# A change to a kernel

A Trainium2 kernel in raw Bass. Each change is traced through the code before it is run; then its result is given, and at the end why.

## The inputs

The reference program's inputs, by name, type and shape:

~~~text
x: float32 [32, 32, 256]
itok_B_0_7: int32 [32]
fside_8xS_0: float32 [8, 32]
L0_cond_weights: float32 [8, 32, 32]
L0_ffn_gate_w: float32 [256, 768]
L0_ffn_up_w: float32 [256, 768]
L0_ffn_down_w: float32 [768, 256]
L0_ffn_gate_scale: float32 [768]
L0_ffn_up_scale: float32 [768]
L0_ffn_down_scale: float32 [256]
~~~

## The kernel

This version passes the check below.

~~~python
from contextlib import ExitStack
import concourse.bass as bass
from concourse import mybir
ALU = mybir.AluOpType
ACT = mybir.ActivationFunctionType
BF16 = mybir.dt.bfloat16
F32 = mybir.dt.float32
F32R = mybir.dt.float32r
I32 = mybir.dt.int32
U32 = mybir.dt.uint32
P = 128
def adaln_ffn(
    nc: bass.Bass,
    x: bass.AP,
    subjects: bass.AP,
    consts: bass.AP,
    weights: bass.AP,
    down_scale: bass.AP,
    out: bass.AP,
):
    B, C, T = out.shape
    D = C
    N = 8
    J = P // C
    G = B // J
    KC = T // P
    IC = weights.shape[0]
    HALVES = 2
    TOK = B * D // HALVES
    GH = G // HALVES
    GU = 2 * KC * P
    WCOL = GU + T
    STEPS = IC * HALVES
    LAG = 2
    SLOTS = 4
    BITS = 3
    PAIRS = N // 2
    EARLY = ((0, KC * P), (KC * P, GU), (GU, WCOL))
    LAST = 2
    LO_ROW = 32
    BR = LO_ROW + N
    WARM = (10, 2, 1)
    STEP = [(i, n) for i in range(IC - 3) for n in range(HALVES)] + [(i, n) for n in range(HALVES)
                                                                     for i in range(IC - 3, IC)]
    HALF_DONE = [max(s for s, (_, m) in enumerate(STEP) if m == n) for n in range(HALVES)]
    assert TOK == 512 and B * C == G * P and weights.shape[2] == WCOL
    EXPONENT = 0x7F800000
    HALF_MORE = 0x00400000
    LEAST = 1.5 * 2.0 ** -6
    SHIFT = 2.0 ** (23 - 3)
    BIAS = N * D
    SCALES = BIAS + D
    CONSTS = SCALES + 2 * IC
    FLAT = G
    out_rows = out.rearrange("(g j) c t -> (j c) g t", j=J)
    with ExitStack() as ctx:
        def sb(name, shape, dt=F32):
            return ctx.enter_context(nc.sbuf_tensor(name, shape, dt))
        def ps(name, shape):
            return ctx.enter_context(nc.psum_tensor(name, shape, F32))
        def sem(name):
            return ctx.enter_context(nc.semaphore(name))
        x_sb = sb("x_sb", [P, G, T])
        subj_i = sb("subj_i", [P, G + B], I32)
        const_in = sb("const_in", [P, CONSTS])
        cond_rep = const_in[:, 0:BIAS].rearrange("p (q e d) -> p q e d", e=2, d=D)
        bias_in = const_in[0:BR, BIAS:BIAS + D]
        scale_col = const_in[:, SCALES:CONSTS]
        down_sc = sb("down_sc", [P, T])
        w_in = sb("w_in", [P, IC, WCOL])
        w_big = sb("w_big", [P, IC, WCOL])
        w_q = sb("w_q", [P, IC, WCOL], F32R)
        bit_of = sb("bit_of", [P, BITS], I32)
        iota_p = sb("iota_p", [BR, 1])
        big_least = sb("big_least", [P, 1])
        warm = sb("warm", [P, TOK], BF16)
        ones_f = sb("ones_f", [BR, P])
        ones_r = sb("ones_r", [BR, P], F32R)
        pick_b = sb("pick_b", [BR, B])
        tree = sb("tree", [P, HALVES, PAIRS, GH, D])
        cond_bd = sb("cond_bd", [P, G, P])
        bias_r = sb("bias_r", [BR, D], F32R)
        bias_tok = sb("bias_tok", [BR, B, D], F32R)
        h_hi = sb("h_hi", [P, HALVES, KC, TOK], F32R)
        h_lo = sb("h_lo", [P, HALVES, KC, TOK], F32R)
        silu = sb("silu", [P, 2, TOK])
        fuse = sb("fuse", [P, SLOTS, TOK])
        f_hi = sb("f_hi", [P, SLOTS, TOK], F32R)
        f_lo = sb("f_lo", [P, SLOTS, TOK], F32R)
        y_sc = sb("y_sc", [P, G, T])
        res = sb("res", [P, G, T])
        acc = ps("acc", [P, 4, 512])
        gu = ps("gu", [P, 2, 2, 512])
        warm_ps = gu[:, 0, 0]
        bits_ps = gu[:, 1, 1, 0:BITS * G].bitcast(I32).rearrange("p (k g) -> p k g", g=G)
        subj_in = sem("subj_in")
        const_ld = sem("const_ld")
        down_sc_ld = sem("down_sc_ld")
        x_ld = [sem(f"x_ld{n}") for n in range(HALVES)]
        w_ld = [sem(f"w_ld{i}") for i in range(IC)]
        warm_set = sem("warm_set")
        iota_made = sem("iota_made")
        ones_set = sem("ones_set")
        least_set = sem("least_set")
        bit_set = sem("bit_set")
        bd_zeroed = sem("bd_zeroed")
        bits_made = sem("bits_made")
        bias_pick_made = sem("bias_pick_made")
        tree_even = [sem(f"tree_even{n}") for n in range(HALVES)]
        tree_level = [sem(f"tree_level{n}") for n in range(HALVES)]
        cond_placed = [sem(f"cond_placed{n}") for n in range(HALVES)]
        bias_hi_made = sem("bias_hi_made")
        bias_lo_made = sem("bias_lo_made")
        bias_placed = sem("bias_placed")
        ones_made = sem("ones_made")
        h_made = sem("h_made")
        h_hi_made = sem("h_hi_made")
        h_lo_made = sem("h_lo_made")
        quant_power = sem("quant_power")
        quant_big = sem("quant_big")
        quant_sum = sem("quant_sum")
        quant_done = sem("quant_done")
        early_power = sem("early_power")
        early_big = sem("early_big")
        early_sum = sem("early_sum")
        early_done = sem("early_done")
        gate_made = sem("gate_made")
        up_made = sem("up_made")
        silu_made = sem("silu_made")
        fuse_made = sem("fuse_made")
        f_hi_made = sem("f_hi_made")
        f_lo_first = sem("f_lo_first")
        f_lo_pool = sem("f_lo_pool")
        f_lo_last = sem("f_lo_last")
        down_made = sem("down_made")
        y_made = sem("y_made")
        y_scaled = sem("y_scaled")
        res_dve = sem("res_dve")
        res_pool = sem("res_pool")
        stored = sem("stored")
        block = ctx.enter_context(nc.Block())
        def lo_wait(eng, s):
            if s == 0:
                eng.wait_ge(f_lo_first, 1)
            else:
                eng.wait_ge(f_lo_pool, s)
        @block.sync
        def _(sp):
            def load_x(n):
                sp.dma_start(x_sb[:, n * GH:(n + 1) * GH], x[n]).then_inc(x_ld[n], 16)
            def load_w(i):
                sp.dma_start(w_in[:, i], weights[i]).then_inc(w_ld[i], 16)
            load_x(0)
            load_w(0)
            load_x(1)
            for i in range(1, IC):
                load_w(i)
            sp.dma_start(down_sc[:], down_scale.partition_broadcast(P)).then_inc(down_sc_ld, 16)
            for m0, m1, pool_tiles, dve_tiles in ((0, 2, 1, 1), (2, 4, 2, 2), (4, 5, 3, 2), (5, 7, 4, 3), (7, 8, 4, 4)):
                sp.wait_ge(res_pool, pool_tiles)
                sp.wait_ge(res_dve, dve_tiles)
                sp.dma_start(out_rows[:, m0:m1], res[:, m0:m1]).then_inc(stored, 16)
            sp.wait_ge(stored, 16 * 5)
        @block.scalar
        def _(act):
            act.dma_start(subj_i[:], subjects).then_inc(subj_in, 16)
            act.dma_start(const_in[:], consts).then_inc(const_ld, 16)
            def big(i):
                act.wait_ge(quant_power, i)
                nc.scalar.activation(w_big[:, i], w_big[:, i], ACT.Relu, bias=big_least[:],
                                     scale=SHIFT).then_inc(quant_big, 1)
            nc.scalar.preload_act_table(ACT.Silu)
            act.wait_ge(const_ld, 16)
            nc.scalar.copy(bias_r[:], bias_in).then_inc(bias_hi_made, 1)
            nc.scalar.copy(tree[:, 1], cond_rep[:, :, 0].unsqueeze(2).to_broadcast([P, PAIRS, GH, D])
                           ).then_inc(tree_even[1], 1)
            def place(n):
                groups = slice(n * GH, (n + 1) * GH)
                act.wait_ge(tree_level[n], BITS)
                for j in range(0, 2):
                    rows = slice(j * C, (j + 1) * C)
                    nc.scalar.copy(cond_bd[rows, groups, j * D:(j + 1) * D],
                                   tree[rows, n, 0]).then_inc(cond_placed[n], 1)
            act.wait_ge(bd_zeroed, 1)
            place(0)
            place(1)
            act.wait_ge(least_set, 1)
            for n in range(HALVES):
                for k in range(KC):
                    act.wait_ge(h_made, KC * n + k + 1)
                    nc.scalar.copy(h_hi[:, n, k], acc[:, KC * n + k]).then_inc(h_hi_made, 1)
                if n == 0:
                    big(1)
            def silu_of(s):
                act.wait_ge(gate_made, s + 1)
                if s >= 2:
                    act.wait_ge(fuse_made, s - 1)
                i = STEP[s][0]
                nc.scalar.activation(silu[:, s % 2], gu[:, s % 2, 0], ACT.Silu,
                                     scale=scale_col[:, i:i + 1]).then_inc(silu_made, 1)
            def round_of(s, cols, count):
                act.wait_ge(fuse_made, count)
                if s >= SLOTS:
                    act.wait_ge(down_made, s - SLOTS + 1)
                nc.scalar.copy(f_hi[:, s % SLOTS, cols], fuse[:, s % SLOTS, cols]).then_inc(f_hi_made, 1)
            for s in range(STEPS):
                silu_of(s)
                if s == 1:
                    big(2)
                elif s == 2:
                    big(3)
                elif s == 4:
                    big(4)
                elif s == 5:
                    big(5)
                if s < STEPS - 1:
                    round_of(s, slice(0, TOK), s + 1)
            for q in range(LAST):
                round_of(STEPS - 1, slice(q * TOK // LAST, (q + 1) * TOK // LAST), STEPS + q)
        @block.gpsimd
        def _(pool):
            nc.gpsimd.iota(iota_p[0:LO_ROW], [[0, 1]], base=0, channel_multiplier=1,
                           allow_small_or_imprecise_dtypes=True).then_inc(iota_made, 1)
            pool.wait_ge(iota_made, 1)
            nc.gpsimd.iota(iota_p[LO_ROW:BR], [[0, 1]], base=0, channel_multiplier=1,
                           allow_small_or_imprecise_dtypes=True).then_inc(iota_made, 1)
            pool.wait_ge(bias_hi_made, 1)
            nc.gpsimd.tensor_tensor(bias_r[LO_ROW:BR], bias_in[LO_ROW:BR], bias_r[LO_ROW:BR].bitcast(F32),
                                    ALU.subtract).then_inc(bias_lo_made, 1)
            pool.wait_ge(bias_pick_made, 1)
            pool.wait_ge(bias_lo_made, 1)
            for n in range(HALVES):
                batches = slice(n * TOK // D, (n + 1) * TOK // D)
                shape = [BR, TOK // D, D]
                nc.gpsimd.tensor_tensor(bias_tok[:, batches], pick_b[:, batches].unsqueeze(2).to_broadcast(shape),
                                        bias_r[:].bitcast(F32).unsqueeze(1).to_broadcast(shape),
                                        ALU.mult).then_inc(bias_placed, 1)
            for e, (lo, hi) in enumerate(EARLY):
                pool.wait_ge(early_big, 1 + (lo >= GU))
                nc.gpsimd.tensor_tensor(w_in[:, 0, lo:hi], w_in[:, 0, lo:hi], w_big[:, 0, lo:hi],
                                        ALU.add).then_inc(early_sum, 1)
                pool.wait_ge(early_sum, e + 1)
                nc.gpsimd.tensor_tensor(w_q[:, 0, lo:hi], w_in[:, 0, lo:hi], w_big[:, 0, lo:hi],
                                        ALU.subtract).then_inc(early_done, 1)
            for s in range(1, STEPS - 1):
                pool.wait_ge(f_hi_made, s + 1)
                if s >= SLOTS:
                    pool.wait_ge(down_made, s - SLOTS + 1)
                nc.gpsimd.tensor_tensor(f_lo[:, s % SLOTS], fuse[:, s % SLOTS],
                                        f_hi[:, s % SLOTS].bitcast(F32),
                                        ALU.subtract).then_inc(f_lo_pool, 1)
            for m, scaled in ((1, 1), (2, 2), (4, 3), (5, 4)):
                pool.wait_ge(x_ld[m // GH], 16)
                pool.wait_ge(y_scaled, scaled)
                nc.gpsimd.tensor_tensor(res[:, m], y_sc[:, m], x_sb[:, m], ALU.add).then_inc(res_pool, 1)
        @block.vector
        def _(dve):
            def power(i):
                dve.wait_ge(w_ld[i], 16)
                nc.vector.tensor_scalar(w_big[:, i].bitcast(U32), w_in[:, i].bitcast(U32), EXPONENT,
                                        HALF_MORE, ALU.bitwise_and, ALU.bitwise_or).then_inc(quant_power, 1)
            def early(e, lo, hi):
                dve.wait_ge(w_ld[0], 16)
                nc.vector.tensor_scalar(w_big[:, 0, lo:hi].bitcast(U32), w_in[:, 0, lo:hi].bitcast(U32),
                                        EXPONENT, HALF_MORE, ALU.bitwise_and, ALU.bitwise_or
                                        ).then_inc(early_power, 1)
                dve.wait_ge(early_power, e + 1)
                nc.vector.tensor_scalar(w_big[:, 0, lo:hi], w_big[:, 0, lo:hi], LEAST, SHIFT,
                                        ALU.max, ALU.mult).then_inc(early_big, 1)
            def add_big(i):
                dve.wait_ge(quant_big, i)
                nc.vector.scalar_tensor_tensor(w_in[:, i], w_big[:, i], LEAST * SHIFT,
                                               w_in[:, i], ALU.add, ALU.add).then_inc(quant_sum, 1)
            def take_big(i):
                dve.wait_ge(quant_sum, i)
                nc.vector.scalar_tensor_tensor(w_q[:, i], w_in[:, i], LEAST * SHIFT,
                                               w_big[:, i], ALU.subtract, ALU.subtract
                                               ).then_inc(quant_done, 1)
            nc.vector.memset(warm[:].bitcast(U32), 0).then_inc(warm_set, 1)
            nc.vector.memset(ones_f[:], 1.0).then_inc(ones_set, 1)
            nc.vector.memset(big_least[:], -LEAST * SHIFT).then_inc(least_set, 1)
            for k in range(BITS):
                nc.vector.memset(bit_of[:, k:k + 1], 1 << k).then_inc(bit_set, 1)
            nc.vector.memset(cond_bd[:], 0.0).then_inc(bd_zeroed, 1)
            dve.wait_ge(ones_set, 1)
            nc.vector.tensor_copy(ones_r[:], ones_f[:]).then_inc(ones_made, 1)
            dve.wait_ge(subj_in, 16)
            dve.wait_ge(bit_set, BITS)
            nc.vector.tensor_tensor(bits_ps, subj_i[:, 0:G].unsqueeze(1).to_broadcast([P, BITS, G]),
                                    bit_of[:].unsqueeze(2).to_broadcast([P, BITS, G]),
                                    ALU.bitwise_and).then_inc(bits_made, 1)
            dve.wait_ge(iota_made, 2)
            nc.vector.tensor_tensor(pick_b[:], subj_i[0:BR, FLAT:FLAT + B], iota_p[:].to_broadcast([BR, B]),
                                    ALU.is_equal).then_inc(bias_pick_made, 1)
            def select(n):
                groups = slice(n * GH, (n + 1) * GH)
                for k in range(BITS):
                    left = PAIRS >> k
                    if k == 0:
                        dve.wait_ge(tree_even[n], 1)
                        to = tree[:, n]
                        data = cond_rep[:, :, 1].unsqueeze(2).to_broadcast([P, PAIRS, GH, D])
                    else:
                        dve.wait_ge(tree_level[n], k)
                        step = 1 << (k - 1)
                        to = tree[:, n, 0:PAIRS:2 * step]
                        data = tree[:, n, step:PAIRS:2 * step]
                    mask = bits_ps[:, k, groups].unsqueeze(1).unsqueeze(3).to_broadcast([P, left, GH, D])
                    nc.vector.copy_predicated(to, mask, data).then_inc(tree_level[n], 1)
            def place(n):
                groups = slice(n * GH, (n + 1) * GH)
                dve.wait_ge(tree_level[n], BITS)
                for j in range(2, J):
                    rows = slice(j * C, (j + 1) * C)
                    nc.vector.tensor_copy(cond_bd[rows, groups, j * D:(j + 1) * D],
                                          tree[rows, n, 0]).then_inc(cond_placed[n], 1)
            dve.wait_ge(const_ld, 16)
            nc.vector.tensor_copy(tree[:, 0], cond_rep[:, :, 0].unsqueeze(2).to_broadcast([P, PAIRS, GH, D])
                                  ).then_inc(tree_even[0], 1)
            dve.wait_ge(bits_made, 1)
            select(0)
            dve.wait_ge(bd_zeroed, 1)
            place(0)
            early(0, 0, GU)
            select(1)
            place(1)
            early(1, GU, WCOL)
            def rest_of_h(n):
                for k in range(KC):
                    dve.wait_ge(h_hi_made, KC * n + k + 1)
                    nc.vector.tensor_tensor(h_lo[:, n, k], acc[:, KC * n + k], h_hi[:, n, k].bitcast(F32),
                                            ALU.subtract).then_inc(h_lo_made, 1)
            rest_of_h(0)
            power(1)
            rest_of_h(1)
            add_big(1)
            take_big(1)
            def fuse_of(s, cols):
                dve.wait_ge(up_made, s + 1)
                dve.wait_ge(silu_made, s + 1)
                if s >= SLOTS:
                    lo_wait(dve, s - SLOTS)
                i = STEP[s][0]
                nc.vector.scalar_tensor_tensor(
                    fuse[:, s % SLOTS, cols], gu[:, s % 2, 1, cols], scale_col[:, IC + i:IC + i + 1],
                    silu[:, s % 2, cols], ALU.mult, ALU.mult).then_inc(fuse_made, 1)
            def rest_of(s, cols, count):
                dve.wait_ge(f_hi_made, count)
                if s >= SLOTS:
                    dve.wait_ge(down_made, s - SLOTS + 1)
                nc.vector.tensor_tensor(f_lo[:, s % SLOTS, cols], fuse[:, s % SLOTS, cols],
                                        f_hi[:, s % SLOTS, cols].bitcast(F32),
                                        ALU.subtract).then_inc(f_lo_last if s == STEPS - 1 else f_lo_first, 1)
            whole = slice(0, TOK)
            def scale_y(m0, m1):
                col = (m0 % 2) * T
                nc.vector.tensor_tensor(y_sc[:, m0:m1],
                                        acc[:, m0 // 2, col:col + (m1 - m0) * T].rearrange("p (m t) -> p m t", t=T),
                                        down_sc[:].unsqueeze(1).to_broadcast([P, m1 - m0, T]),
                                        ALU.mult).then_inc(y_scaled, 1)
            def add_x(m, count):
                dve.wait_ge(y_scaled, count)
                nc.vector.tensor_tensor(res[:, m], y_sc[:, m], x_sb[:, m], ALU.add).then_inc(res_dve, 1)
            for s in range(STEPS - 1):
                fuse_of(s, whole)
                if s == 0:
                    power(2)
                    rest_of(0, whole, 1)
                elif s == 1:
                    power(3)
                    add_big(2)
                elif s == 2:
                    take_big(2)
                    add_big(3)
                elif s == 3:
                    take_big(3)
                    power(4)
                elif s == 4:
                    power(5)
                    add_big(4)
                elif s == 5:
                    take_big(4)
                    add_big(5)
                elif s == 6:
                    take_big(5)
            dve.wait_ge(down_sc_ld, 16)
            for n in range(HALVES):
                dve.wait_ge(x_ld[n], 16)
            dve.wait_ge(down_made, HALF_DONE[0] + 1)
            scale_y(0, 2)
            scale_y(2, 4)
            add_x(0, 1)
            pieces = [slice(q * TOK // LAST, (q + 1) * TOK // LAST) for q in range(LAST)]
            for q in range(LAST):
                fuse_of(STEPS - 1, pieces[q])
            for q in range(LAST):
                rest_of(STEPS - 1, pieces[q], STEPS + q)
            add_x(3, 2)
            dve.wait_ge(y_made, 2)
            scale_y(4, 5)
            scale_y(5, 6)
            dve.wait_ge(y_made, 4)
            scale_y(6, 8)
            add_x(6, 5)
            add_x(7, 5)
        @block.tensor
        def _(pe):
            def keep_warm(count):
                for _ in range(count):
                    nc.tensor.matmul(warm_ps, warm[:, 0:P], warm[:], start=True, stop=True)
            pe.wait_ge(warm_set, 1)
            keep_warm(WARM[0])
            pe.wait_ge(tree_level[0], 1)
            keep_warm(WARM[1])
            pe.wait_ge(tree_level[0], BITS)
            keep_warm(WARM[2])
            for n in range(HALVES):
                pe.wait_ge(cond_placed[n], J)
                pe.wait_ge(x_ld[n], 16)
                for k in range(KC):
                    bank = acc[:, KC * n + k]
                    for g in range(GH):
                        nc.tensor.matmul(bank[:, g * P:(g + 1) * P], x_sb[:, n * GH + g, k * P:(k + 1) * P],
                                         cond_bd[:, n * GH + g], start=(g == 0), stop=False,
                                         skip_group_check=True)
                    if k == 0:
                        pe.wait_ge(ones_made, 1)
                        pe.wait_ge(bias_placed, n + 1)
                    nc.tensor.matmul(bank, ones_r[:], bias_tok[:, n * TOK // D:(n + 1) * TOK // D],
                                     start=False, stop=True, skip_group_check=True).then_inc(h_made, 1)
            GU_ORDER = (((0, 0), (1, 0), (0, 1), (1, 1)), ((0, 0), (0, 1), (1, 0), (1, 1)))
            def gate_up(s):
                i, n = STEP[s]
                if s >= 2:
                    pe.wait_ge(silu_made, s - 1)
                if i == 0:
                    pe.wait_ge(early_done, 1)
                else:
                    pe.wait_ge(quant_done, i)
                for v, part in GU_ORDER[s < 2]:
                    h, h_sem = ((h_hi, h_hi_made), (h_lo, h_lo_made))[v]
                    if part == 1 and v == 0 and i == 0:
                        pe.wait_ge(early_done, 2)
                    if part == 1 and v == 0 and s >= 2:
                        pe.wait_ge(fuse_made, s - 1)
                    for k in range(KC):
                        if s < 2:
                            pe.wait_ge(h_sem, KC * n + k + 1)
                        col = (part * KC + k) * P
                        last = nc.tensor.matmul(gu[:, s % 2, part], w_q[:, i, col:col + P], h[:, n, k],
                                                start=(v == 0 and k == 0), stop=(v == 1 and k == KC - 1))
                    if v == 1:
                        last.then_inc((gate_made, up_made)[part], 1)
            def down_tile(s, v, m):
                i, n = STEP[s]
                tile = n * GH + m
                return nc.tensor.matmul(acc[:, tile // 2, (tile % 2) * T:(tile % 2 + 1) * T],
                                        (f_hi, f_lo)[v][:, s % SLOTS, m * P:(m + 1) * P], w_q[:, i, GU:WCOL],
                                        start=(i == 0 and v == 0 and tile % 2 == 0),
                                        stop=(i == IC - 1 and v == 1), skip_group_check=True)
            def down(s):
                i, n = STEP[s]
                if i == 0:
                    pe.wait_ge(early_done, 3)
                pe.wait_ge(f_hi_made, s + 1)
                for m in range(GH):
                    down_tile(s, 0, m)
                lo_wait(pe, s)
                for m in range(GH):
                    last = down_tile(s, 1, m)
                last.then_inc(down_made, 1)
            for s in range(STEPS):
                gate_up(s)
                if s >= LAG:
                    down(s - LAG)
            down(STEPS - 2)
            for q in range(LAST):
                pe.wait_ge(f_hi_made, STEPS + q)
                for m in range(q * GH // LAST, (q + 1) * GH // LAST):
                    down_tile(STEPS - 1, 0, m)
                pe.wait_ge(f_lo_last, q + 1)
                for m in range(q * GH // LAST, (q + 1) * GH // LAST):
                    down_tile(STEPS - 1, 1, m).then_inc(y_made, 1)
def _layouts(inputs):
    import numpy as np
    x = np.asarray(inputs["x"])
    subjects = np.asarray(inputs["itok_B_0_7"]).reshape(-1)
    bias = np.asarray(inputs["fside_8xS_0"])
    cond = np.asarray(inputs["L0_cond_weights"])
    gate, up, down = (np.asarray(inputs[f"L0_ffn_{n}_w"]) for n in ("gate", "up", "down"))
    scales = [np.asarray(inputs[f"L0_ffn_{n}_scale"]) for n in ("gate", "up")]
    b, c, t = x.shape
    n, _, d = cond.shape
    j = P // c
    g = b // j
    kc, ic = t // P, gate.shape[1] // P
    halves = x.reshape(2, g // 2, j, c, t).transpose(0, 2, 3, 1, 4).reshape(2, P, g // 2, t)
    own = np.repeat(subjects.reshape(g, j).T, c, axis=0)
    subj = np.concatenate([own, np.tile(subjects[None], (P, 1))], axis=1)
    cond_rows = np.tile(cond.transpose(1, 0, 2).reshape(c, n * d), (j, 1))
    bias_rows = np.zeros((P, d), bias.dtype)
    bias_rows[0:n] = bias
    bias_rows[32:32 + n] = bias
    scale_cols = np.concatenate([s.reshape(ic, P).T for s in scales], axis=1)
    consts = np.concatenate([cond_rows, bias_rows, scale_cols], axis=1)
    parts = [w.reshape(kc, P, ic, P).transpose(2, 1, 0, 3).reshape(ic, P, kc * P) for w in (gate, up)]
    weights = np.concatenate([*parts, down.reshape(ic, P, t)], axis=2)
    return {"x": halves, "subjects": subj, "consts": consts, "weights": weights,
            "down_scale": np.asarray(inputs["L0_ffn_down_scale"])}
def kernel(**inputs):
    import numpy as _np
    import concourse.bacc as _bacc
    from concourse import mybir as _mybir
    from concourse.bass_utils import run_bass_kernel_spmd as _run
    nc = _bacc.Bacc("TRN2", target_bir_lowering=False, num_devices=1)
    arrays, args = {}, []
    for name, a in _layouts(inputs).items():
        a = _np.ascontiguousarray(a)
        arrays[f"in_{name}_dram"] = a
        args.append(nc.dram_tensor(f"in_{name}_dram", a.shape, _mybir.dt.from_np(a.dtype), kind="ExternalInput").ap())
    shape = _np.asarray(inputs["x"]).shape
    args.append(nc.dram_tensor("out_0_dram", shape, _mybir.dt.float32, kind="ExternalOutput").ap())
    adaln_ffn(nc, *args)
    r = _run(nc, [arrays], core_ids=[0])
    return r.results[0]["out_0_dram"]
~~~

## The check

Each version is built for the chip and then run in the instruction-level simulator with its race detector on. The run must end, and the outputs must be finite and agree with the reference within bounds. A version can fail by a data race, a semaphore race, a deadlock, NaN or inf, wrong values, a read of memory that it has not written, or a refusal by the build. The simulator fills memory that was never written with NaN and refuses most reads of bytes that still belong to an earlier tile.

## Change 1, to the kernel above

~~~diff
--- before.py
+++ after.py
@@ -35,18 +35,16 @@
     SLOTS = 4
     BITS = 3
     PAIRS = N // 2
-    EARLY = ((0, KC * P), (KC * P, GU), (GU, WCOL))
     LAST = 2
     LO_ROW = 32
-    BR = LO_ROW + N
-    WARM = (10, 2, 1)
+    WARM = (8, 2, 1, 1)
     STEP = [(i, n) for i in range(IC - 3) for n in range(HALVES)] + [(i, n) for n in range(HALVES)
                                                                      for i in range(IC - 3, IC)]
     HALF_DONE = [max(s for s, (_, m) in enumerate(STEP) if m == n) for n in range(HALVES)]
     assert TOK == 512 and B * C == G * P and weights.shape[2] == WCOL
     EXPONENT = 0x7F800000
-    HALF_MORE = 0x00400000
-    LEAST = 1.5 * 2.0 ** -6
+    LEAST = 2.0 ** -6
+    BELOW = 1.0 - 2.0 ** -15
     SHIFT = 2.0 ** (23 - 3)
     BIAS = N * D
     SCALES = BIAS + D
@@ -64,35 +62,36 @@
         subj_i = sb("subj_i", [P, G + B], I32)
         const_in = sb("const_in", [P, CONSTS])
         cond_rep = const_in[:, 0:BIAS].rearrange("p (q e d) -> p q e d", e=2, d=D)
-        bias_in = const_in[0:BR, BIAS:BIAS + D]
+        bias_in = const_in[:, BIAS:BIAS + D]
         scale_col = const_in[:, SCALES:CONSTS]
         down_sc = sb("down_sc", [P, T])
         w_in = sb("w_in", [P, IC, WCOL])
         w_big = sb("w_big", [P, IC, WCOL])
         w_q = sb("w_q", [P, IC, WCOL], F32R)
         bit_of = sb("bit_of", [P, BITS], I32)
-        iota_p = sb("iota_p", [BR, 1])
+        iota_p = sb("iota_p", [P, 1])
         big_least = sb("big_least", [P, 1])
-        warm = sb("warm", [P, TOK], BF16)
-        ones_f = sb("ones_f", [BR, P])
-        ones_r = sb("ones_r", [BR, P], F32R)
-        pick_b = sb("pick_b", [BR, B])
-        tree = sb("tree", [P, HALVES, PAIRS, GH, D])
+        warm = sb("warm", [P, P], BF16)
+        ones_f = sb("ones_f", [P, P])
+        ones_r = sb("ones_r", [P, P], F32R)
+        pick_b = sb("pick_b", [P, B])
         cond_bd = sb("cond_bd", [P, G, P])
-        bias_r = sb("bias_r", [BR, D], F32R)
-        bias_tok = sb("bias_tok", [BR, B, D], F32R)
+        bits_sb = sb("bits_sb", [P, BITS - 1, G], I32)
+        bias_r = sb("bias_r", [P, D], F32R)
+        bias_tok = sb("bias_tok", [P, B, D], F32R)
         h_hi = sb("h_hi", [P, HALVES, KC, TOK], F32R)
         h_lo = sb("h_lo", [P, HALVES, KC, TOK], F32R)
         silu = sb("silu", [P, 2, TOK])
-        fuse = sb("fuse", [P, SLOTS, TOK])
         f_hi = sb("f_hi", [P, SLOTS, TOK], F32R)
         f_lo = sb("f_lo", [P, SLOTS, TOK], F32R)
         y_sc = sb("y_sc", [P, G, T])
         res = sb("res", [P, G, T])
         acc = ps("acc", [P, 4, 512])
         gu = ps("gu", [P, 2, 2, 512])
+        gu_flat = gu.rearrange("p s w c -> p (s w c)")
         warm_ps = gu[:, 0, 0]
-        bits_ps = gu[:, 1, 1, 0:BITS * G].bitcast(I32).rearrange("p (k g) -> p k g", g=G)
+        tree = [gu_flat[:, at:at + 512].rearrange("p (q g d) -> p q g d", g=GH, d=D) for at in (512 + 256, 3 * 512)]
+        bits = [acc[:, 3, 0:G].bitcast(I32), bits_sb[:, 0], bits_sb[:, 1]]
         subj_in = sem("subj_in")
         const_ld = sem("const_ld")
         down_sc_ld = sem("down_sc_ld")
@@ -118,20 +117,16 @@
         h_lo_made = sem("h_lo_made")
         quant_power = sem("quant_power")
         quant_big = sem("quant_big")
-        quant_sum = sem("quant_sum")
-        quant_done = sem("quant_done")
-        early_power = sem("early_power")
-        early_big = sem("early_big")
-        early_sum = sem("early_sum")
-        early_done = sem("early_done")
+        sum_dve = sem("sum_dve")
+        sum_pool = sem("sum_pool")
+        quant_dve = sem("quant_dve")
+        quant_pool = sem("quant_pool")
         gate_made = sem("gate_made")
         up_made = sem("up_made")
         silu_made = sem("silu_made")
         fuse_made = sem("fuse_made")
         f_hi_made = sem("f_hi_made")
-        f_lo_first = sem("f_lo_first")
-        f_lo_pool = sem("f_lo_pool")
-        f_lo_last = sem("f_lo_last")
+        f_lo_made = sem("f_lo_made")
         down_made = sem("down_made")
         y_made = sem("y_made")
         y_scaled = sem("y_scaled")
@@ -139,21 +134,28 @@
         res_pool = sem("res_pool")
         stored = sem("stored")
         block = ctx.enter_context(nc.Block())
-        def lo_wait(eng, s):
-            if s == 0:
-                eng.wait_ge(f_lo_first, 1)
-            else:
-                eng.wait_ge(f_lo_pool, s)
+        GATE = KC * P
+        BIGS = ((0, 0, GU), (1, 0, WCOL), (0, GU, WCOL)) + tuple((i, 0, WCOL) for i in range(2, IC))
+        DVE_PIECES = ((0, 0, GATE), (0, GU, WCOL), (2, 0, WCOL), (1, GU, WCOL))
+        POOL_PIECES = ((0, GATE, GU), (1, 0, GU)) + tuple((i, 0, WCOL) for i in range(3, IC))
+        def big_count(i, lo):
+            return 1 + [b for b, (t, l, h) in enumerate(BIGS) if t == i and l <= lo < h][0]
+        def wait_quant(eng, i, lo):
+            for pieces, done in ((DVE_PIECES, quant_dve), (POOL_PIECES, quant_pool)):
+                for e, (t, l, h) in enumerate(pieces):
+                    if t == i and l <= lo < h:
+                        eng.wait_ge(done, e + 1)
         @block.sync
         def _(sp):
             def load_x(n):
                 sp.dma_start(x_sb[:, n * GH:(n + 1) * GH], x[n]).then_inc(x_ld[n], 16)
             def load_w(i):
                 sp.dma_start(w_in[:, i], weights[i]).then_inc(w_ld[i], 16)
+            sp.dma_start(const_in[:], consts).then_inc(const_ld, 16)
             load_x(0)
-            load_w(0)
+            load_w(1)
             load_x(1)
-            for i in range(1, IC):
+            for i in range(2, IC):
                 load_w(i)
             sp.dma_start(down_sc[:], down_scale.partition_broadcast(P)).then_inc(down_sc_ld, 16)
             for m0, m1, pool_tiles, dve_tiles in ((0, 2, 1, 1), (2, 4, 2, 2), (4, 5, 3, 2), (5, 7, 4, 3), (7, 8, 4, 4)):
@@ -164,15 +166,17 @@
         @block.scalar
         def _(act):
             act.dma_start(subj_i[:], subjects).then_inc(subj_in, 16)
-            act.dma_start(const_in[:], consts).then_inc(const_ld, 16)
-            def big(i):
-                act.wait_ge(quant_power, i)
-                nc.scalar.activation(w_big[:, i], w_big[:, i], ACT.Relu, bias=big_least[:],
-                                     scale=SHIFT).then_inc(quant_big, 1)
+            act.dma_start(w_in[:, 0], weights[0]).then_inc(w_ld[0], 16)
+            def big(b):
+                i, lo, hi = BIGS[b]
+                act.wait_ge(quant_power, 1 + max(i, 0 if b == 0 else 1))
+                nc.scalar.activation(w_big[:, i, lo:hi], w_big[:, i, lo:hi], ACT.Relu, bias=big_least[:],
+                                     scale=BELOW * SHIFT).then_inc(quant_big, 1)
             nc.scalar.preload_act_table(ACT.Silu)
             act.wait_ge(const_ld, 16)
-            nc.scalar.copy(bias_r[:], bias_in).then_inc(bias_hi_made, 1)
-            nc.scalar.copy(tree[:, 1], cond_rep[:, :, 0].unsqueeze(2).to_broadcast([P, PAIRS, GH, D])
+            nc.scalar.copy(tree[0][:, 2:PAIRS], cond_rep[:, 2:PAIRS, 0].unsqueeze(2).to_broadcast([P, 2, GH, D])
+                           ).then_inc(tree_even[0], 1)
+            nc.scalar.copy(tree[1], cond_rep[:, :, 0].unsqueeze(2).to_broadcast([P, PAIRS, GH, D])
                            ).then_inc(tree_even[1], 1)
             def place(n):
                 groups = slice(n * GH, (n + 1) * GH)
@@ -180,17 +184,21 @@
                 for j in range(0, 2):
                     rows = slice(j * C, (j + 1) * C)
                     nc.scalar.copy(cond_bd[rows, groups, j * D:(j + 1) * D],
-                                   tree[rows, n, 0]).then_inc(cond_placed[n], 1)
+                                   tree[n][rows, 0]).then_inc(cond_placed[n], 1)
+            def high_of_h(n, k):
+                act.wait_ge(h_made, KC * n + k + 1)
+                nc.scalar.copy(h_hi[:, n, k], acc[:, KC * n + k]).then_inc(h_hi_made, 1)
             act.wait_ge(bd_zeroed, 1)
+            act.wait_ge(least_set, 1)
             place(0)
+            big(0)
+            high_of_h(0, 0)
+            big(1)
             place(1)
-            act.wait_ge(least_set, 1)
-            for n in range(HALVES):
-                for k in range(KC):
-                    act.wait_ge(h_made, KC * n + k + 1)
-                    nc.scalar.copy(h_hi[:, n, k], acc[:, KC * n + k]).then_inc(h_hi_made, 1)
-                if n == 0:
-                    big(1)
+            high_of_h(0, 1)
+            big(2)
+            high_of_h(1, 0)
+            high_of_h(1, 1)
             def silu_of(s):
                 act.wait_ge(gate_made, s + 1)
                 if s >= 2:
@@ -202,83 +210,66 @@
                 act.wait_ge(fuse_made, count)
                 if s >= SLOTS:
                     act.wait_ge(down_made, s - SLOTS + 1)
-                nc.scalar.copy(f_hi[:, s % SLOTS, cols], fuse[:, s % SLOTS, cols]).then_inc(f_hi_made, 1)
+                nc.scalar.copy(f_hi[:, s % SLOTS, cols], gu[:, s % 2, 1, cols]).then_inc(f_hi_made, 1)
             for s in range(STEPS):
                 silu_of(s)
-                if s == 1:
-                    big(2)
-                elif s == 2:
-                    big(3)
-                elif s == 4:
-                    big(4)
-                elif s == 5:
-                    big(5)
+                if s < IC - 2:
+                    big(s + 3)
                 if s < STEPS - 1:
                     round_of(s, slice(0, TOK), s + 1)
             for q in range(LAST):
                 round_of(STEPS - 1, slice(q * TOK // LAST, (q + 1) * TOK // LAST), STEPS + q)
         @block.gpsimd
         def _(pool):
-            nc.gpsimd.iota(iota_p[0:LO_ROW], [[0, 1]], base=0, channel_multiplier=1,
+            nc.gpsimd.iota(iota_p[:], [[0, 1]], base=0, channel_multiplier=1,
                            allow_small_or_imprecise_dtypes=True).then_inc(iota_made, 1)
             pool.wait_ge(iota_made, 1)
-            nc.gpsimd.iota(iota_p[LO_ROW:BR], [[0, 1]], base=0, channel_multiplier=1,
+            nc.gpsimd.iota(iota_p[LO_ROW:2 * LO_ROW], [[0, 1]], base=0, channel_multiplier=1,
                            allow_small_or_imprecise_dtypes=True).then_inc(iota_made, 1)
+            pool.wait_ge(iota_made, 2)
+            pool.wait_ge(const_ld, 16)
+            nc.gpsimd.tensor_copy(bias_r[:], bias_in).then_inc(bias_hi_made, 1)
             pool.wait_ge(bias_hi_made, 1)
-            nc.gpsimd.tensor_tensor(bias_r[LO_ROW:BR], bias_in[LO_ROW:BR], bias_r[LO_ROW:BR].bitcast(F32),
-                                    ALU.subtract).then_inc(bias_lo_made, 1)
+            nc.gpsimd.tensor_tensor(bias_r[LO_ROW:2 * LO_ROW], bias_in[LO_ROW:2 * LO_ROW],
+                                    bias_r[LO_ROW:2 * LO_ROW].bitcast(F32), ALU.subtract).then_inc(bias_lo_made, 1)
             pool.wait_ge(bias_pick_made, 1)
             pool.wait_ge(bias_lo_made, 1)
             for n in range(HALVES):
                 batches = slice(n * TOK // D, (n + 1) * TOK // D)
-                shape = [BR, TOK // D, D]
+                shape = [P, TOK // D, D]
                 nc.gpsimd.tensor_tensor(bias_tok[:, batches], pick_b[:, batches].unsqueeze(2).to_broadcast(shape),
                                         bias_r[:].bitcast(F32).unsqueeze(1).to_broadcast(shape),
                                         ALU.mult).then_inc(bias_placed, 1)
-            for e, (lo, hi) in enumerate(EARLY):
-                pool.wait_ge(early_big, 1 + (lo >= GU))
-                nc.gpsimd.tensor_tensor(w_in[:, 0, lo:hi], w_in[:, 0, lo:hi], w_big[:, 0, lo:hi],
-                                        ALU.add).then_inc(early_sum, 1)
-                pool.wait_ge(early_sum, e + 1)
-                nc.gpsimd.tensor_tensor(w_q[:, 0, lo:hi], w_in[:, 0, lo:hi], w_big[:, 0, lo:hi],
-                                        ALU.subtract).then_inc(early_done, 1)
-            for s in range(1, STEPS - 1):
-                pool.wait_ge(f_hi_made, s + 1)
-                if s >= SLOTS:
-                    pool.wait_ge(down_made, s - SLOTS + 1)
-                nc.gpsimd.tensor_tensor(f_lo[:, s % SLOTS], fuse[:, s % SLOTS],
-                                        f_hi[:, s % SLOTS].bitcast(F32),
-                                        ALU.subtract).then_inc(f_lo_pool, 1)
+            for e, (i, lo, hi) in enumerate(POOL_PIECES):
+                pool.wait_ge(quant_big, big_count(i, lo))
+                nc.gpsimd.tensor_tensor(w_in[:, i, lo:hi], w_in[:, i, lo:hi], w_big[:, i, lo:hi],
+                                        ALU.add).then_inc(sum_pool, 1)
+                pool.wait_ge(sum_pool, e + 1)
+                nc.gpsimd.tensor_tensor(w_q[:, i, lo:hi], w_in[:, i, lo:hi], w_big[:, i, lo:hi],
+                                        ALU.subtract).then_inc(quant_pool, 1)
             for m, scaled in ((1, 1), (2, 2), (4, 3), (5, 4)):
                 pool.wait_ge(x_ld[m // GH], 16)
                 pool.wait_ge(y_scaled, scaled)
                 nc.gpsimd.tensor_tensor(res[:, m], y_sc[:, m], x_sb[:, m], ALU.add).then_inc(res_pool, 1)
         @block.vector
         def _(dve):
-            def power(i):
+            def power(i, lo=0, hi=WCOL):
                 dve.wait_ge(w_ld[i], 16)
-                nc.vector.tensor_scalar(w_big[:, i].bitcast(U32), w_in[:, i].bitcast(U32), EXPONENT,
-                                        HALF_MORE, ALU.bitwise_and, ALU.bitwise_or).then_inc(quant_power, 1)
-            def early(e, lo, hi):
-                dve.wait_ge(w_ld[0], 16)
-                nc.vector.tensor_scalar(w_big[:, 0, lo:hi].bitcast(U32), w_in[:, 0, lo:hi].bitcast(U32),
-                                        EXPONENT, HALF_MORE, ALU.bitwise_and, ALU.bitwise_or
-                                        ).then_inc(early_power, 1)
-                dve.wait_ge(early_power, e + 1)
-                nc.vector.tensor_scalar(w_big[:, 0, lo:hi], w_big[:, 0, lo:hi], LEAST, SHIFT,
-                                        ALU.max, ALU.mult).then_inc(early_big, 1)
-            def add_big(i):
-                dve.wait_ge(quant_big, i)
-                nc.vector.scalar_tensor_tensor(w_in[:, i], w_big[:, i], LEAST * SHIFT,
-                                               w_in[:, i], ALU.add, ALU.add).then_inc(quant_sum, 1)
-            def take_big(i):
-                dve.wait_ge(quant_sum, i)
-                nc.vector.scalar_tensor_tensor(w_q[:, i], w_in[:, i], LEAST * SHIFT,
-                                               w_big[:, i], ALU.subtract, ALU.subtract
-                                               ).then_inc(quant_done, 1)
+                nc.vector.tensor_scalar(w_big[:, i, lo:hi].bitcast(U32), w_in[:, i, lo:hi].bitcast(U32), EXPONENT,
+                                        0, ALU.bitwise_and, ALU.bitwise_or).then_inc(quant_power, 1)
+            def add_big(e):
+                i, lo, hi = DVE_PIECES[e]
+                dve.wait_ge(quant_big, big_count(i, lo))
+                nc.vector.tensor_tensor(w_in[:, i, lo:hi], w_in[:, i, lo:hi], w_big[:, i, lo:hi],
+                                        ALU.add).then_inc(sum_dve, 1)
+            def take_big(e):
+                i, lo, hi = DVE_PIECES[e]
+                dve.wait_ge(sum_dve, e + 1)
+                nc.vector.tensor_tensor(w_q[:, i, lo:hi], w_in[:, i, lo:hi], w_big[:, i, lo:hi],
+                                        ALU.subtract).then_inc(quant_dve, 1)
             nc.vector.memset(warm[:].bitcast(U32), 0).then_inc(warm_set, 1)
             nc.vector.memset(ones_f[:], 1.0).then_inc(ones_set, 1)
-            nc.vector.memset(big_least[:], -LEAST * SHIFT).then_inc(least_set, 1)
+            nc.vector.memset(big_least[:], LEAST * SHIFT).then_inc(least_set, 1)
             for k in range(BITS):
                 nc.vector.memset(bit_of[:, k:k + 1], 1 << k).then_inc(bit_set, 1)
             nc.vector.memset(cond_bd[:], 0.0).then_inc(bd_zeroed, 1)
@@ -286,26 +277,28 @@
             nc.vector.tensor_copy(ones_r[:], ones_f[:]).then_inc(ones_made, 1)
             dve.wait_ge(subj_in, 16)
             dve.wait_ge(bit_set, BITS)
-            nc.vector.tensor_tensor(bits_ps, subj_i[:, 0:G].unsqueeze(1).to_broadcast([P, BITS, G]),
-                                    bit_of[:].unsqueeze(2).to_broadcast([P, BITS, G]),
+            nc.vector.tensor_tensor(bits[0], subj_i[:, 0:G], bit_of[:, 0:1].to_broadcast([P, G]),
+                                    ALU.bitwise_and).then_inc(bits_made, 1)
+            nc.vector.tensor_tensor(bits_sb[:], subj_i[:, 0:G].unsqueeze(1).to_broadcast([P, BITS - 1, G]),
+                                    bit_of[:, 1:BITS].unsqueeze(2).to_broadcast([P, BITS - 1, G]),
                                     ALU.bitwise_and).then_inc(bits_made, 1)
             dve.wait_ge(iota_made, 2)
-            nc.vector.tensor_tensor(pick_b[:], subj_i[0:BR, FLAT:FLAT + B], iota_p[:].to_broadcast([BR, B]),
+            nc.vector.tensor_tensor(pick_b[:], subj_i[:, FLAT:FLAT + B], iota_p[:].to_broadcast([P, B]),
                                     ALU.is_equal).then_inc(bias_pick_made, 1)
             def select(n):
                 groups = slice(n * GH, (n + 1) * GH)
                 for k in range(BITS):
                     left = PAIRS >> k
                     if k == 0:
-                        dve.wait_ge(tree_even[n], 1)
-                        to = tree[:, n]
+                        dve.wait_ge(tree_even[n], 2 - n)
+                        to = tree[n]
                         data = cond_rep[:, :, 1].unsqueeze(2).to_broadcast([P, PAIRS, GH, D])
                     else:
                         dve.wait_ge(tree_level[n], k)
                         step = 1 << (k - 1)
-                        to = tree[:, n, 0:PAIRS:2 * step]
-                        data = tree[:, n, step:PAIRS:2 * step]
-                    mask = bits_ps[:, k, groups].unsqueeze(1).unsqueeze(3).to_broadcast([P, left, GH, D])
+                        to = tree[n][:, 0:PAIRS:2 * step]
+                        data = tree[n][:, step:PAIRS:2 * step]
+                    mask = bits[k][:, groups].unsqueeze(1).unsqueeze(3).to_broadcast([P, left, GH, D])
                     nc.vector.copy_predicated(to, mask, data).then_inc(tree_level[n], 1)
             def place(n):
                 groups = slice(n * GH, (n + 1) * GH)
@@ -313,44 +306,42 @@
                 for j in range(2, J):
                     rows = slice(j * C, (j + 1) * C)
                     nc.vector.tensor_copy(cond_bd[rows, groups, j * D:(j + 1) * D],
-                                          tree[rows, n, 0]).then_inc(cond_placed[n], 1)
+                                          tree[n][rows, 0]).then_inc(cond_placed[n], 1)
             dve.wait_ge(const_ld, 16)
-            nc.vector.tensor_copy(tree[:, 0], cond_rep[:, :, 0].unsqueeze(2).to_broadcast([P, PAIRS, GH, D])
+            nc.vector.tensor_copy(tree[0][:, 0:2], cond_rep[:, 0:2, 0].unsqueeze(2).to_broadcast([P, 2, GH, D])
                                   ).then_inc(tree_even[0], 1)
-            dve.wait_ge(bits_made, 1)
+            dve.wait_ge(bits_made, 2)
             select(0)
             dve.wait_ge(bd_zeroed, 1)
             place(0)
-            early(0, 0, GU)
+            power(0)
+            power(1)
             select(1)
             place(1)
-            early(1, GU, WCOL)
+            add_big(0)
+            take_big(0)
             def rest_of_h(n):
                 for k in range(KC):
                     dve.wait_ge(h_hi_made, KC * n + k + 1)
                     nc.vector.tensor_tensor(h_lo[:, n, k], acc[:, KC * n + k], h_hi[:, n, k].bitcast(F32),
                                             ALU.subtract).then_inc(h_lo_made, 1)
             rest_of_h(0)
-            power(1)
             rest_of_h(1)
-            add_big(1)
-            take_big(1)
+            power(2)
             def fuse_of(s, cols):
                 dve.wait_ge(up_made, s + 1)
                 dve.wait_ge(silu_made, s + 1)
-                if s >= SLOTS:
-                    lo_wait(dve, s - SLOTS)
                 i = STEP[s][0]
                 nc.vector.scalar_tensor_tensor(
-                    fuse[:, s % SLOTS, cols], gu[:, s % 2, 1, cols], scale_col[:, IC + i:IC + i + 1],
+                    gu[:, s % 2, 1, cols], gu[:, s % 2, 1, cols], scale_col[:, IC + i:IC + i + 1],
                     silu[:, s % 2, cols], ALU.mult, ALU.mult).then_inc(fuse_made, 1)
             def rest_of(s, cols, count):
                 dve.wait_ge(f_hi_made, count)
                 if s >= SLOTS:
                     dve.wait_ge(down_made, s - SLOTS + 1)
-                nc.vector.tensor_tensor(f_lo[:, s % SLOTS, cols], fuse[:, s % SLOTS, cols],
+                nc.vector.tensor_tensor(f_lo[:, s % SLOTS, cols], gu[:, s % 2, 1, cols],
                                         f_hi[:, s % SLOTS, cols].bitcast(F32),
-                                        ALU.subtract).then_inc(f_lo_last if s == STEPS - 1 else f_lo_first, 1)
+                                        ALU.subtract).then_inc(f_lo_made, 1)
             whole = slice(0, TOK)
             def scale_y(m0, m1):
                 col = (m0 % 2) * T
@@ -364,25 +355,22 @@
             for s in range(STEPS - 1):
                 fuse_of(s, whole)
                 if s == 0:
-                    power(2)
-                    rest_of(0, whole, 1)
-                elif s == 1:
-                    power(3)
-                    add_big(2)
+                    add_big(1)
+                    take_big(1)
                 elif s == 2:
                     take_big(2)
+                elif s == 3:
                     add_big(3)
+                    take_big(3)
+                rest_of(s, whole, s + 1)
+                if s == 0:
+                    power(3)
+                elif s == 1:
+                    add_big(2)
                 elif s == 3:
-                    take_big(3)
                     power(4)
                 elif s == 4:
                     power(5)
-                    add_big(4)
-                elif s == 5:
-                    take_big(4)
-                    add_big(5)
-                elif s == 6:
-                    take_big(5)
             dve.wait_ge(down_sc_ld, 16)
             for n in range(HALVES):
                 dve.wait_ge(x_ld[n], 16)
@@ -407,13 +395,12 @@
         def _(pe):
             def keep_warm(count):
                 for _ in range(count):
-                    nc.tensor.matmul(warm_ps, warm[:, 0:P], warm[:], start=True, stop=True)
+                    nc.tensor.matmul(warm_ps, warm[:], warm[:].unsqueeze(1).to_broadcast([P, TOK // P, P]), start=True, stop=True)
             pe.wait_ge(warm_set, 1)
             keep_warm(WARM[0])
-            pe.wait_ge(tree_level[0], 1)
-            keep_warm(WARM[1])
-            pe.wait_ge(tree_level[0], BITS)
-            keep_warm(WARM[2])
+            for k in range(BITS):
+                pe.wait_ge(tree_level[0], k + 1)
+                keep_warm(WARM[k + 1])
             for n in range(HALVES):
                 pe.wait_ge(cond_placed[n], J)
                 pe.wait_ge(x_ld[n], 16)
@@ -433,16 +420,13 @@
                 i, n = STEP[s]
                 if s >= 2:
                     pe.wait_ge(silu_made, s - 1)
-                if i == 0:
-                    pe.wait_ge(early_done, 1)
-                else:
-                    pe.wait_ge(quant_done, i)
+                wait_quant(pe, i, 0)
                 for v, part in GU_ORDER[s < 2]:
                     h, h_sem = ((h_hi, h_hi_made), (h_lo, h_lo_made))[v]
                     if part == 1 and v == 0 and i == 0:
-                        pe.wait_ge(early_done, 2)
+                        wait_quant(pe, i, GATE)
                     if part == 1 and v == 0 and s >= 2:
-                        pe.wait_ge(fuse_made, s - 1)
+                        pe.wait_ge(f_lo_made, s - 1)
                     for k in range(KC):
                         if s < 2:
                             pe.wait_ge(h_sem, KC * n + k + 1)
@@ -460,12 +444,11 @@
                                         stop=(i == IC - 1 and v == 1), skip_group_check=True)
             def down(s):
                 i, n = STEP[s]
-                if i == 0:
-                    pe.wait_ge(early_done, 3)
+                wait_quant(pe, i, GU)
                 pe.wait_ge(f_hi_made, s + 1)
                 for m in range(GH):
                     down_tile(s, 0, m)
-                lo_wait(pe, s)
+                pe.wait_ge(f_lo_made, s + 1)
                 for m in range(GH):
                     last = down_tile(s, 1, m)
                 last.then_inc(down_made, 1)
@@ -478,7 +461,7 @@
                 pe.wait_ge(f_hi_made, STEPS + q)
                 for m in range(q * GH // LAST, (q + 1) * GH // LAST):
                     down_tile(STEPS - 1, 0, m)
-                pe.wait_ge(f_lo_last, q + 1)
+                pe.wait_ge(f_lo_made, STEPS + q)
                 for m in range(q * GH // LAST, (q + 1) * GH // LAST):
                     down_tile(STEPS - 1, 1, m).then_inc(y_made, 1)
 def _layouts(inputs):
~~~

### Trace

1. The diff in order, sizes first: `B * C == G * P` and `TOK == 512` give G=8, GH=4. Banks `KC * n + k` fill four, so KC=2, T=256, GU=512, WCOL=768. `power(5)` as the last weight tile gives IC=6, STEPS=12.
 - Constants: `EARLY`, `BR` and `HALF_MORE` go; `WARM` and `LEAST` change; `BELOW` is new.
 - Buffers: bias and iota buffers grow to 128 rows; SBUF `tree` and `fuse` go; `bits_sb` is new; `tree` moves to `gu` PSUM, bit 0 to `acc` bank 3.
 - Semaphores: `early_*`, `quant_sum/done` and the three `f_lo_*` go; `sum_*`, `quant_dve/pool` and `f_lo_made` come.
 - Piece tables `BIGS`, `DVE_PIECES`, `POOL_PIECES`, `wait_quant`.
 - Sync and scalar: loads redistributed; `big(b)` re-indexed and rescheduled; `round_of` reads PSUM.
 - Pool: bias rounding, quantising pieces, no `f_lo`.
 - Vector: `power`, `add_big`, `take_big`; `select`; in-place fuse; loop schedule.
 - Tensor: warm-up operand, new waits.

2. Space. `tree` (4 KiB a partition) and `fuse` (8 KiB) leave SBUF; the additions are 64 bytes of `bits_sb` and unused rows of existing columns. `warm` shrinks. PSUM still has `acc` and `gu` at four banks each. No space issue.

3. Tree placement. `tree[0]` is flat columns 768..1279: q 0,1 lie in gu bank 1, q 2,3 in bank 2. `tree[1]` is bank 3, and warm-up writes bank 0. The scalar engine fills `tree[0][:, 2:PAIRS]` while the vector engine fills `tree[0][:, 0:2]`, on different banks. `tree_even[n], 2 - n` asks for 2 and 1, the full totals. Does any `copy_predicated` read two PSUM tensors? The Trainium skill's PSUM page says a second PSUM input to a VectorE instruction reads as zeros. At k=0 the mask is in `acc` and the data in `const_in`; at k=1,2 the mask is in `bits_sb` and the data in `tree`. One PSUM input each time.

4. Reuse of those banks. `acc` bank 3 is overwritten by the h matmul with n=1, k=1, behind `pe.wait_ge(cond_placed[n], J)`, which follows `select(1)`. `gate_up(0)` writes gu banks 0 and 1 and `gate_up(1)` banks 2 and 3, both after both `cond_placed` waits. Closed. In `place`, scalar and vector read one bank on different 32-row quadrants, which that page's measurements found clean.

5. Bias. `bias_rows` is now read on all 128 rows, and `_layouts` builds all 128. Iota rows 32..63 are rewritten 0..31 after `iota_made` 1. Rows 8..31, 40..63 and 64..127 hold numbers above 7 and match no subject. `bias_r` is copied, then rows 32..63 become the remainder after `bias_hi_made`. All rows are written before `bias_tok`.

6. Quantising arithmetic. With w of exponent e, `w_big` becomes 2^20(2^e(1-2^-15)+2^-6). At e=-6 it is 2^15-0.5, just under the next binade, so the ulp is 2^-9 = 2^(e-3). At e=8 it is 2^28+2^13, still above 2^28 after a negative w. In ulps it is even wherever a tie can occur. An all-zero w gives 2^14. The values hold.

7. Startup order. Vector: `place(0)`, `power(0)`, `power(1)` (`quant_power`=2), `select(1)`, `place(1)`, `add_big(0)` (`quant_big`>=1), `take_big(0)`, four `rest_of_h`, `power(2)` (3). Scalar: `place(0)`, `big(0)` needs 1, `high_of_h(0, 0)`, `big(1)` needs 2, `place(1)`, `high_of_h(0, 1)`, `big(2)` needs `1 + max(0, 1)` = 2, then the n=1 copies. `quant_big`=3. Nothing circular.

8. Fused PSUM. `fuse_of` has one PSUM input (`gu`) and SBUF `silu`; `rest_of` has `gu` and SBUF `f_hi`. `gate_up(s)` overwrites part 1 only after `f_lo_made` >= s-1, meaning step s-2's remainder, which itself follows the scalar copy. Part 0 waits `silu_made`. Closed.

9. Does the main loop's schedule match the waits of `big`? The scalar loop is `silu_of(s)`, then `if s < IC - 2: big(s + 3)`, then `round_of`. So s=0..3 issue `big(3)` to `big(6)`, for tiles 2..5, needing `quant_power` 3, 4, 5, 6. The vector loop issues `power(3)` after `rest_of` at s=0, `power(4)` after `rest_of` at s=3, and `power(5)` after `rest_of` at s=4.

10. Trip s=0. Scalar: `big(3)` needs 3, already there from `power(2)`; then `round_of(0)` makes `f_hi_made`=1. Vector: `fuse_of(0)`, `add_big(1)` (`quant_big`>=3), `take_big(1)`, `rest_of(0)`, `power(3)` makes 4.

11. Trip s=1. Scalar: `big(4)` needs 4, met; `round_of(1)` makes `f_hi_made`=2. Vector: `fuse_of(1)`, `rest_of(1)`, `add_big(2)` with `big_count(2, 0)` = 4, met.

12. Trip s=2. Scalar: `silu_of(2)`, then `big(5)`, with `BIGS[5]` = (4, 0, 768), executes `act.wait_ge(quant_power, 5)`. The count is 4. Vector: `fuse_of(2)` and `take_big(2)` run, then `rest_of(2, whole, 3)` executes `dve.wait_ge(f_hi_made, 3)`. The third increment comes only from `round_of(2)`, which sits behind `big(5)` on the scalar queue. The fifth `quant_power` increment comes only from `power(4)`, which sits behind `rest_of(2)` and all of s=3 on the vector queue.

13. Can another engine supply either count? `f_hi_made` is incremented only in `high`-part `round_of`, and `quant_power` only in `power`. The Trainium skill's PSUM page calls both the ScalarE and VectorE queues strict FIFO, so neither later instruction can pass its wait. Two engines hold each other, on every schedule. The tensor engine stops in turn, at `gate_up(4)`, whose part 1 needs `f_lo_made` 3.

14. The remaining piece waits, briefly. i=1 needs `quant_pool` 2; its down columns need `quant_dve` 4, which comes at vector s=3. i=2 needs `quant_dve` 3, from s=2. `POOL_PIECES` and `DVE_PIECES` cover disjoint columns, so their `w_in` and `w_q` writes do not meet. The final waits `STEPS + q` match the shared `f_lo_made`, had they been reached. No race appears before step 12.

15. Weighing. PSUM placement, bias rows and rounding constants close. The certain fault is the cycle of step 12: `big(5)` waits for `power(4)`, scheduled one trip after the `rest_of(2)` that itself waits for the scalar copy behind `big(5)`. The forecast is a deadlock at s=2.

Verdict before the run: it deadlocks (chance of passing: 3 in 100).

### Result

The version deadlocked.

~~~text
DeadlockException: Deadlock detected!
simulate(): machine quiescent with 20 timeline(s) still parked — deadlock:
  core 0 I-123: parked on SemWait { wait: SyncWait { sync_type: semaphore, id: 132, ant_name: Some("quant_power"), wait_mode: sem_ge_imm, wait_value: Some(5), wait_reg: None }, receive_overhead_ns: 8 }
  core 0 I-211: parked on SemWait { wait: SyncWait { sync_type: semaphore, id: 133, ant_name: Some("quant_big"), wait_mode: sem_ge_imm, wait_value: Some(6), wait_reg: None }, receive_overhead_ns: 35 }
  core 0 I-311: parked on SemWait { wait: SyncWait { sync_type: semaphore, id: 142, ant_name: Some("f_hi_made"), wait_mode: sem_ge_imm, wait_value: Some(3), wait_reg: None }, receive_overhead_ns: 7 }
  core 0 I-531: parked on SemWait { wait: SyncWait { sync_type: semaphore, id: 143, ant_name: Some("f_lo_made"), wait_mode: sem_ge_imm, wait_value: Some(3), wait_reg: None }, receive_overhead_ns: 29 }
[cut]
~~~

## Trying a fix

Step 12 found this cycle: scalar is parked on `quant_power` 5, vector on `f_hi_made` 3; Pool's `quant_big` 6 and tensor's `f_lo_made` 3 follow. `power(4)` must precede `rest_of(2)`. `big(6)` repeats the slip: `power(5)` must precede `rest_of(3)`. Both calls move earlier.

~~~diff
--- before.py
+++ after.py
@@ -368,7 +368,6 @@
                 elif s == 1:
                     add_big(2)
-                elif s == 3:
                     power(4)
-                elif s == 4:
+                elif s == 2:
                     power(5)
             dve.wait_ge(down_sc_ld, 16)
~~~

`quant_power` reaches 5 at the end of vector trip 1 and 6 at the end of trip 2, so `big(5)` and `big(6)` find their counts before the `rest_of` that depends on them. Tiles 4 and 5 are untouched until then, and `add_big(2)` needs only `quant_big` 4. The remaining risk is a hidden fault in the unrun tail, where the two halves of the last step share one `gu` bank between scalar and vector, or in the values. Chance of passing: 85 in 100.

The patched version failed with a data race.

~~~text
PsumBankConflict: PSUM bank conflict (core 0): Activation READ(gu) and the earlier DVE WRITE(gu) both use PSUM bank 7, partitions 0-31, and nothing orders them: the earlier instruction is DVE instruction #67 and engine Activation is only synchronized with DVE instructions through #66. Two engines may not access one 2048-byte PSUM bank within the same 32-partition quadrant at the same time, reads included and whether or not their bytes overlap (here partitions 0-127 on DVE and 0-127 on Activation): the bank is one single-ported RAM per partition and the hardware does not arbitrate. On trn2 the NEFF runs to completion and NRT reports TRAINIUM_NC_ERROR_TYPE_PSUM_COLLISION (NRT_EXEC_COMPLETED_WITH_ERR, code 1004), a colliding read can return corrupted data and a colliding Activation or DVE write is mostly dropped; measured for every pairing of a PE write, an Activation read or write and a DVE read or write in one block, clean across quadrants and across banks. Order the two with a semaphore wait, or put them on different banks. (neuron-cc's scheduler fences such pairs, in a pass concours
~~~

### A second try, on top of the first

The deadlock is gone; the run now shows a fault it hid. The message, cut at its end, names an Activation read of `gu` in bank 7 unordered against DVE instruction #67. `acc` takes banks 0 to 3, so bank 7 is `gu[:, 1, 1]`. With C = D = 32, counting vector instructions from one makes #66 and #67 the two `fuse_of(STEPS - 1, pieces[q])`. The first `round_of` waits only for `fuse_made` 12 and, since `round_of` now reads `gu`, meets the second fuse. The slip recurs: the first final `rest_of` waits for `f_hi_made` 12 and reads that bank beside the second copy. Each group must wait for the previous pair's total, 13. Raising these two counts needs no other buffer.

~~~diff
--- before.py
+++ after.py
@@ -219,5 +219,5 @@
                     round_of(s, slice(0, TOK), s + 1)
             for q in range(LAST):
-                round_of(STEPS - 1, slice(q * TOK // LAST, (q + 1) * TOK // LAST), STEPS + q)
+                round_of(STEPS - 1, slice(q * TOK // LAST, (q + 1) * TOK // LAST), STEPS + LAST - 1)
         @block.gpsimd
         def _(pool):
@@ -382,5 +382,5 @@
                 fuse_of(STEPS - 1, pieces[q])
             for q in range(LAST):
-                rest_of(STEPS - 1, pieces[q], STEPS + q)
+                rest_of(STEPS - 1, pieces[q], STEPS + LAST - 1)
             add_x(3, 2)
             dve.wait_ge(y_made, 2)
~~~

Both last fuses now end before either scalar copy, and both copies before either remainder, so bank 7 has one engine at a time. No cycle arises: the vector issues both fuses before it waits, and the scalar issues both copies without the remainders. The tensor waits still find 12 and 13 in order. What remains is an unseen fault after this point, or wrong values; the tail's `acc` waits are unchanged from the passing kernel. Chance of passing: 88 in 100.

The patched version passed the check.

The run confirms that both faults are cured under the check; the version was not run on a chip. No run tested either hunk of the second try alone, and none showed the hazard of the last `rest_of`. The overlap of the two final halves between scalar and vector is given up. "must precede" holds only with the scalar order kept, since later `big` calls would also do; "must wait" names one order that works: while both halves share a bank, any waits that let the two engines use it only in turn would also do.

## Why change 1 failed

In-order queues decide the first fault, as step 13 says: a count must not sit behind a wait that needs it. Before the change `big(4)` came one trip after `power(4)`, and Pool made `f_lo` there. The second rests on the Trainium skill's PSUM page: two engines collide in one bank and quadrant even at disjoint columns. Before, `fuse` lay in SBUF. A chip would hang likewise at the first fault (not run).

The trace in hindsight. Step 12 decided the deadlock, with step 13 excluding any other source; both hold.

Step 8 is false in "Closed." for the last step: it orders whole steps and the tensor engine's overwrite, but not the two pieces of s=11, which share `gu[:, 1, 1]`. Once the cycle was gone, the second run showed that conflict.

Step 15's "PSUM placement, bias rows and rounding constants close" is false for the same bank. The patched version passes, so the run bears out the bias rows and the rounding constants within the check's bounds.

To carry over. When work is moved between or within in-order engine queues, write each wait beside the trip that supplies its count, and check that the supplier does not itself wait on something queued behind that wait. When a buffer moves into PSUM, also recheck every two accesses by different engines to one bank and 32-partition quadrant, the pieces of a split step included.
